# A change to a kernel

A Trainium2 kernel in Tile. Each change is traced through the code before it is run; then its result is given, and at the end why.

## The inputs

From the reference program:

~~~python
kernel_name = 'mk_decoder_preln_d2_seqx_r8_a07fb5'
~~~

The reference program's inputs, by name, type and shape:

~~~text
x: float32 [1, 1024, 128]
ctx_768: float32 [1, 6404, 96]
L0_attn_w_q: float32 [128, 128]
L0_attn_w_k: float32 [128, 128]
L0_attn_w_v: float32 [128, 128]
L0_attn_w_o: float32 [128, 128]
L0_xattn_wq: float32 [128, 128]
L0_xattn_bq: float32 [128]
L0_xattn_wk: float32 [96, 128]
L0_xattn_bk: float32 [128]
L0_xattn_wv: float32 [96, 128]
L0_xattn_bv: float32 [128]
L0_xattn_wo: float32 [128, 128]
L0_xattn_bo: float32 [128]
L0_ffn_rw1: float32 [128, 512]
L0_ffn_rb1: float32 [512]
L0_ffn_rw2: float32 [512, 8]
L0_ffn_rb2: float32 [8]
L0_ffn_W1: float32 [8, 128, 512]
L0_ffn_b1: float32 [8, 512]
L0_ffn_W2: float32 [8, 512, 128]
L0_ffn_b2: float32 [8, 128]
L1_attn_Wq: float32 [128, 128]
L1_attn_bq: float32 [128]
L1_attn_Wdown: float32 [128, 32]
L1_attn_bdown: float32 [32]
L1_attn_Wup: float32 [32, 256]
L1_attn_bup: float32 [256]
L1_attn_Wout: float32 [128, 128]
L1_attn_bout: float32 [128]
L1_xattn_w_q: float32 [128, 1024]
L1_xattn_w_kv: float32 [96, 2048]
L1_xattn_w_out: float32 [1024, 128]
L1_xattn_b_out: float32 [128]
L1_ffn_Wg: float32 [128, 8]
L1_ffn_bg: float32 [8]
L1_ffn_W1: float32 [8, 128, 512]
L1_ffn_W2: float32 [8, 512, 128]
L1_ffn_W3: float32 [8, 128, 512]
~~~

## The kernel

This version passes the check below. Parts that the changes do not touch are left out, as marked.

~~~python
from collections import deque
from contextlib import ExitStack
import numpy as np
import concourse.bass as bass
import concourse.tile as tile
from concourse import mybir
from concourse.masks import make_identity
FP = mybir.dt.float32
FPR = mybir.dt.float32r
BF = mybir.dt.bfloat16
I32 = mybir.dt.int32
AF = mybir.ActivationFunctionType
ALU = mybir.AluOpType
AX = mybir.AxisListType
PSUM = bass.MemoryType.PSUM
DRAM = bass.MemoryType.DRAM
T = 1024
TH = 512
E = 128
H = 16
HP = 8
DH = 8
SK = 6404
NKT = 51
CTX = 96
NE = 8
FF = 512
NC = FF // 128
EPS = 1e-5
D_LO = 1e-26
D_HI = 1e30
VW = 9 * H
NFLAG = 32
ISQ8 = float(1.0 / np.sqrt(np.float32(8.0)))
NEG = -3.0e38
def ktile(j, s):
    return min(128, s - 128 * j)
class Task:
    def __init__(self, gen):
        self.gen, self.done = gen, False
    def step(self):
        if not self.done:
            try:
                next(self.gen)
            except StopIteration:
                self.done = True
    def finish(self):
        while not self.done:
            self.step()
class Decoder:
    def __init__(self, tc, io, out, exact_max, flags=None):
        self.tc, self.nc, self.io, self.out = tc, tc.nc, io, out
        self.exact = exact_max
        self.flags = flags
        self.nflag = 0
        self.pre = "g_" if exact_max else "f_"
        self.tasks = deque()
    def pool(self, ctx, name, bufs=1, **kw):
        if "space" not in kw:
            kw["reuse_waits"] = "tile"
        return ctx.enter_context(self.tc.tile_pool(name=self.pre + name, bufs=bufs, **kw))
    def mm(self, out, lhsT, rhs, start=True, stop=True, **kw):
        self.nc.tensor.matmul(out=out, lhsT=lhsT, rhs=rhs, start=start, stop=stop, **kw)
    def sc(self, name="sc"):
        return self.ps.tile([128, 2, 512], FP, name=name, tag="sc")
    def bank(self, name="acc"):
        return self.pa.tile([128, 512], FP, name=name, tag="acc")
    def wk(self, i, name, dtype=FP):
        return self.wkp.tile([128, TH], dtype, name=name, tag=f"s{i}")
    def spawn(self, gen):
        t = Task(gen)
        self.tasks.append(t)
        return t
    def tick(self, n=1):
        for _ in range(n):
            while self.tasks and self.tasks[0].done:
                self.tasks.popleft()
            if self.tasks:
                self.tasks[0].step()
    def need(self, *tasks):
        for t in tasks:
            t.finish()
# ... lines 83 to 137 left out
    def chain(self, *gens):
        for g in gens:
            yield from g
    def pause(self, n):
        for _ in range(n):
            yield
    def store(self, h):
        self.nc.sync.dma_start(
            out=self.out.rearrange("o (t p) d -> p (o t) d", p=128)[:, 4 * h:4 * h + 4, :], in_=self.x[h])
    def setup(self, ctx):
# ... lines 148 to 159 left out
        for h in range(2):
            self.x[h] = self.xp.tile([128, 4, E], FP, name="x", tag=f"x{h}")
            (nc.sync if h == 0 else nc.scalar).dma_start(out=self.x[h], in_=xin[:, 4 * h:4 * h + 4, :])
        self.ident = c.tile([128, 128], FP, name="ident")
        make_identity(nc, self.ident)
        self.ones = c.tile([128, 128], FP, name="ones")
        nc.vector.memset(self.ones, 1.0)
        self.onesb = c.tile([128, 128], BF, name="onesb")
        nc.vector.memset(self.onesb, 1.0)
        self.mhalf = c.tile([128, 4], FP, name="mhalf")
        nc.vector.memset(self.mhalf, -0.5)
        self.half = c.tile([128, 1], FP, name="half")
        nc.vector.memset(self.half, 0.5)
        bf = c.tile([128, H, DH], FP, name="blkf")
# ... lines 174 to 178 left out
        self.blk = c.tile([128, 128], BF, name="blk")
        nc.vector.tensor_copy(self.blk, bf.rearrange("p h d -> p (h d)"))
        self.identb = c.tile([128, 128], BF, name="identb")
        nc.vector.tensor_copy(self.identb, self.ident)
        self.tri = c.tile([128, 256], BF, name="tri")
# ... lines 184 to 186 left out
        self.half2 = c.tile([128, 32], BF, name="half2")
# ... lines 188 to 190 left out
    def new_flag(self):
        f = self.flags[:, self.nflag:self.nflag + 1]
        self.nflag += 1
        return f
    def bcast_row(self, pool, ap, n, name):
        t = pool.tile([128, n], FP, name=name)
        self.nc.sync.dma_start(out=t, in_=ap.rearrange("(o d) -> o d", o=1).broadcast_to([128, n]))
        return t
    def load(self, pool, name, shape, eng=None):
        t = pool.tile(shape, FP, name=name)
        (eng or self.nc.sync).dma_start(out=t, in_=self.io[name])
        return t
    def norm_steps(self, h):
        nc = self.nc
        x = self.x[h]
        st = self.lnp.tile([128, 4, 6], FP, name="ln_st", tag=f"st{h}")
        mv = self.lnp.tile([128, 4, 2], FP, name="ln_mv", tag=f"mv{h}")
        ve = self.lnp.tile([128, 4], FP, name="ln_ve", tag=f"ve{h}")
        rs = self.lnp.tile([128, 4], FP, name="ln_rs", tag=f"rs{h}")
        xn = self.lnp.tile([128, 4, E], FP, name="ln_xn", tag=f"xn{h}")
        xT = self.lnp.tile([128, TH], FP, name="ln_xT", tag=f"xT{h}")
        for t in range(4):
            nc.vector.bn_stats(out=st[:, t, :], in_=x[:, t, :])
        for t in range(4):
            nc.vector.bn_aggr(out=mv[:, t, :], in_=st[:, t, :])
        nc.gpsimd.tensor_scalar(ve, mv[:, :, 1], EPS, None, ALU.add)
        nc.gpsimd.tensor_tensor(rs, ve, self.mhalf, ALU.pow)
        yield
        for t in range(4):
            nc.vector.tensor_scalar(xn[:, t, :], x[:, t, :], mv[:, t, 0:1], rs[:, t:t + 1],
                                    ALU.subtract, ALU.mult)
        yield
        tp = self.sc("tp")
        for t in range(4):
            nc.tensor.transpose(tp[:, 0, 128 * t:128 * t + 128], xn[:, t, :], self.ident)
        nc.vector.tensor_copy(xT, tp[:, 0, :])
        self.xn[h], self.xT[h] = xn, xT
        yield
    def split3(self, dst, src, tmp):
        nc = self.nc
        nc.vector.tensor_copy(dst[0], src)
        nc.vector.tensor_tensor(tmp, src, dst[0], ALU.subtract)
        nc.vector.tensor_copy(dst[1], tmp)
        nc.vector.tensor_tensor(dst[2], tmp, dst[1], ALU.subtract)
    def write_q(self, aug, q6):
        dma = self.nc.sync.dma_start
        dma(out=aug[:, 0:6, :], in_=q6)
        dma(out=aug[:, 6:8, :], in_=q6[:, 0:2, :])
    def write_k(self, aug, k4, eng=None):
        dma = (eng or self.nc.sync).dma_start
        n = k4.shape[-1]
        dma(out=aug[:, 0:3, :], in_=k4[:, 0:1, :].broadcast_to([128, 3, n]))
        dma(out=aug[:, 3:6, :], in_=k4[:, 1:4, :])
        dma(out=aug[:, 6:8, :], in_=k4[:, 3:4, :].broadcast_to([128, 2, n]))
    def head_norms(self, src, n, dst):
        sq = self.wkp.tile([128, TH], BF, name="sq", tag="sq")
        self.nc.gpsimd.tensor_tensor(sq[:, 0:n], src, src, ALU.mult)
        t = self.sc("nm")
        self.mm(t[:, 0, 0:n], self.blk, sq[:, 0:n])
        self.nc.vector.tensor_reduce(dst, t[:, 0, 0:n], AX.X, ALU.max)
        return t[:, 0, 0:n]
    def shift_row(self, q2, qmx, kmx, dst):
        nc = self.nc
        s = [self.wkp.tile([128, 1], FP, name=f"sh{i}") for i in range(5)]
        nc.vector.tensor_scalar(s[0], qmx, 1e-30, None, ALU.max)
        nc.vector.tensor_tensor(s[1], kmx, s[0], ALU.mult)
        nc.vector.reciprocal(s[2], s[0])
        nc.vector.tensor_tensor(s[2], kmx, s[2], ALU.mult)
        nc.gpsimd.tensor_tensor(s[3], s[1], self.half, ALU.pow)
        nc.gpsimd.tensor_tensor(s[4], s[2], self.half, ALU.pow)
        nc.vector.tensor_scalar(s[3], s[3], -0.0625, None, ALU.mult)
        nc.vector.tensor_scalar(s[4], s[4], -0.0625, None, ALU.mult)
        nc.vector.tensor_scalar(dst, q2, s[4], s[3], ALU.mult, ALU.add)
    def q_steps(self, L, h, qT, kmx):
        nc = self.nc
        q6 = self.wkp.tile([128, 6, TH], BF, name="q6", tag="q6")
# ... lines 267 to 273 left out
        else:
            mq = self.wkp.tile([128, 1], FP, name="mq", tag="mq")
# ... lines 276 to 280 left out
    def open_l0(self, ctx):
        nc, io = self.nc, self.io
        sp = self.pool(ctx, "l0")
# ... lines 284 to 286 left out
        self.ctxT = kp.tile([CTX + 1, SK], FP, name="ctxT")
# ... lines 288 to 292 left out
        Kt = [kp.tile([128, SK], BF, name=f"kt{i}") for i in range(2)]
        Qt = [kp.tile([128, 2, TH], BF, name=f"qt{i}") for i in range(2)]
# ... lines 295 to 297 left out
        self.a0["ka"] = dp.tile([128, 8, T], BF, name="a0_ka")
        self.x0["ka"] = dp.tile([3, 128, SK], BF, name="x0_ka")
        self.x0["one"] = dp.tile([4, SK // 4], BF, name="x0_one")
        for L in (self.a0, self.x0):
            L["qa"] = [dp.tile([128, 8, TH], BF, name=f"{L['name']}_qa{h}") for h in range(2)]
            L["od"] = [dp.tile([HP, 4, 32, TH], FP, name=f"{L['name']}_od{h}") for h in range(2)]
# ... lines 304 to 314 left out
        self.a0["mx"] = [sp.tile([128, 2], FP, name=f"a0_mx{h}") for h in range(2)]
        self.x0["kmax"] = sp.tile([128, 16], FP, name="x0_kmax")
        self.a0["V"] = [sp.tile([128, 4 * VW + 24], FP, name=f"va{h}") for h in range(2)]
        self.V0 = sp.tile([128, NKT * VW + 24], FP, name="V0")
    def open_a0(self, ctx):
        qp = self.pool(ctx, "a0_q")
        self.a0["Q"] = [qp.tile([128, 4, 2, TH], BF, name=f"qb{i}") for i in range(2)]
    def init_l0(self):
        nc = self.nc
        for n, Q in ((0, self.a0["Q"][0]), (1, self.a0["Q"][1]), (2, self.x0["Q"][0]), (3, self.x0["Q"][1])):
            Q = Q if n < 2 else Q.unsqueeze(1)
# ... lines 326 to 328 left out
        one = self.x0["sp"].tile([4, SK // 4], BF, name="one")
# ... lines 330 to 335 left out
    def v_view(self, V):
        n = V.shape[-1] - 24
        return V[:, 0:n].rearrange("p (t h n) -> p t h n", h=H, n=DH + 1)
    def a0_pre(self, h):
# ... lines 340 to 345 left out
        c10 = L["t2"].tile([128, 10, TH], BF, name="k4", tag="k4")
        r = L["t2"].tile([128, 2, TH], FP, name="kr", tag="kr", bufs=1)
# ... lines 348 to 351 left out
        if not self.exact:
            sq = L["t2"].tile([128, 2, TH], BF, name="ksq", tag="ksq", bufs=1)
# ... lines 354 to 375 left out
        pv = self.sc("pv")
# ... lines 377 to 380 left out
    def k0_steps(self):
# ... lines 382 to 384 left out
        for c in range(nch):
# ... lines 386 to 391 left out
            k4 = L["t2"].tile([128, 3, T], BF, name="k4", tag="k4")
            r = L["t2"].tile([128, T], FP, name="kr", tag="kr", bufs=1)
# ... lines 394 to 396 left out
            if not self.exact:
                sq = L["t2"].tile([128, T], BF, name="ksq", tag="ksq", bufs=1)
# ... lines 399 to 411 left out
        if not self.exact:
            km = L["sp"].tile([128, 1], FP, name="x0_km")
# ... lines 414 to 434 left out
    def x0_pre(self, h):
        nc, L = self.nc, self.x0
        yield from self.norm_steps(h)
        pj = self.sc("pj")
        self.mm(pj[:, 0, :], L["wq"], self.xT[h])
        qT = self.wk(4, "qT")
        nc.vector.tensor_scalar(qT, pj[:, 0, :], L["bq"], None, ALU.add)
        yield
        yield from self.q_steps(L, h, qT, L.get("km"))
# ... lines 444 to 474 left out
    def attend8(self, h, s, causal, L, tick=1, lag=1, ahead=None):
# ... lines 476 to 485 left out
        def fetch(p):
            if p < HP:
                return self.load_ops(L, h, s, p)
            if ahead is not None:
                ahead()
        def offset(j):
            return max(0, 128 * j - TH * h) if causal and j >= 2 else 0
        def scores(i):
# ... lines 494 to 497 left out
            for j in js:
# ... lines 499 to 507 left out
                t = P[(i, j)] = self.pp.tile([128, 2, TH], FP, name="P", tag="P")
                nc.scalar.activation(t[0:kw, :, off:TH], sc[0:kw, :, off:TH], AF.Exp, scale=ISQ8)
        def pv(i):
# ... lines 511 to 525 left out
            if i % npg == npg - 1:
                ae = L["t2"].tile([128, TH], FP, name="ae", tag="ae")
# ... lines 528 to 536 left out
        for i in range(len(groups) - lag, len(groups)):
            pv(i)
    def tail8(self, h, L):
        nc = self.nc
# ... lines 541 to 543 left out
        for r in range(2):
            nc.sync.dma_start(out=dn[r], in_=od[r][:, 8:9, :].broadcast_to([H, DH, TH]))
            nc.sync.dma_start(out=ot[r], in_=od[r][:, 0:8, :])
        base = self.x[h]
        if L["bo"] is not None:
            base = self.wk(4, "xb").rearrange("p (t d) -> p t d", d=E)
            nc.gpsimd.tensor_tensor(base, self.x[h], L["bo"].unsqueeze(1).broadcast_to([128, 4, E]), ALU.add)
        yield from self.pause(3)
        nc.vector.tensor_tensor(dn[0], dn[0], dn[1], ALU.add)
        nc.vector.reciprocal(dn[1], dn[0])
        yield
        nc.vector.tensor_tensor(ot[0], ot[0], ot[1], ALU.add)
        nc.vector.tensor_tensor(ot[0], ot[0], dn[1], ALU.mult)
        yield from self.pause(3)
        t = self.sc("op")
        for k in range(4):
            self.mm(t[:, 0, 128 * k:128 * k + 128], ot[0][:, 128 * k:128 * k + 128], L["wo"])
        xn = self.xp.tile([128, 4, E], FP, name="x", tag=f"x{h}")
        nc.vector.tensor_tensor(xn, base, t[:, 0, :].rearrange("p (t d) -> p t d", d=E), ALU.add)
        self.x[h] = xn
        yield
        self.check_den(dn[0], D_LO, D_HI)
        yield
    def check_den(self, den, lo, hi):
        if self.exact:
            return
        nc = self.nc
        a, b = self.wk(6, "ck_a"), self.wk(7, "ck_b")
        nc.gpsimd.tensor_scalar(a, den, lo, None, ALU.is_ge)
        nc.gpsimd.tensor_scalar(b, den, hi, None, ALU.is_le)
        nc.gpsimd.tensor_tensor(a, a, b, ALU.mult)
        nc.vector.tensor_reduce(self.new_flag(), a, AX.X, ALU.min)
    def max_rows8(self, h, s, causal, Kt, Qt):
        nc = self.nc
        for hh in range(2):
            b = 64 * hh
            m = self.gp.tile([128, 4], FP, name="mx")
            for t in range(4):
                lim = TH * h + 128 * (t + 1) if causal else s
                nch = (lim + 1023) // 1024
                mc = self.gp.tile([128, 8], FP, name="mc")
                for c in range(nch):
# ... lines 586 to 592 left out
                    if causal:
                        src = self.gp.tile([128, 1024], FP, name="msb")
                        nc.scalar.copy(src[:, 0:w], sc[:, 0:w])
                        nc.gpsimd.affine_select(out=src[:, w - 128:w], in_=src[:, w - 128:w], pattern=[[-1, 128]],
                                                compare_op=ALU.is_ge, fill=NEG, base=0, channel_multiplier=1)
                    nc.vector.tensor_reduce(mc[:, c:c + 1], src[:, 0:w], AX.X, ALU.max)
                nc.vector.tensor_reduce(m[:, t:t + 1], mc[:, 0:nch], AX.X, ALU.max)
            self.neg_rows(self.gp, self.gd, m, [Qt[b + 8 * i + 4:b + 8 * i + 5, hh, :] for i in range(3)])
    def neg_rows(self, pool, dpool, m, dst):
        nc = self.nc
        nm = pool.tile([128, 4], FP, name="nm_a")
        tmp = pool.tile([128, 4], FP, name="nm_t")
        s3 = pool.tile([128, 3, 4], BF, name="nm_b")
        f3 = pool.tile([128, 3, 4], FP, name="nm_f")
        nc.vector.tensor_scalar(nm, m, -1.0, None, ALU.mult)
        self.split3([s3[:, i, :] for i in range(3)], nm, tmp)
        nc.vector.tensor_copy(f3, s3)
        tp = self.sc("nmp")
        nc.tensor.transpose(tp[0:12, 0, 0:128], f3.rearrange("p a b -> p (a b)"), self.ident)
        tb = pool.tile([12, 128], BF, name="nm_o")
        nc.vector.tensor_copy(tb, tp[0:12, 0, 0:128])
        d = dpool.tile([12, 128], BF, name="nm_d")
# ... lines 615 to 617 left out
    def gates(self, pool, lg, bias, tri):
# ... lines 619 to 621 left out
        s = pool.tile(s3, FP, name="g_s")
        nc.vector.tensor_tensor(s, lg, bias.unsqueeze(1).broadcast_to(s3), ALU.add)
        gt = pool.tile(sh, FP, name="g_gt")
        ge = pool.tile(sh, FP, name="g_ge")
        sf = s.unsqueeze(2).broadcast_to(sh)
        se = s.unsqueeze(3).broadcast_to(sh)
        nc.vector.tensor_tensor(gt, sf, se, ALU.is_gt)
        nc.vector.tensor_tensor(ge, sf, se, ALU.is_ge)
        nc.vector.tensor_tensor(ge, ge, tri.unsqueeze(1).broadcast_to(sh), ALU.mult)
        nc.vector.tensor_tensor(gt, gt, ge, ALU.max)
        rk = pool.tile(s3, FP, name="g_rk")
        nc.vector.tensor_reduce(rk, gt, AX.X, ALU.add)
        m = pool.tile([128, 4], FP, name="g_m")
        nc.vector.tensor_reduce(m, s, AX.X, ALU.max)
        d = pool.tile(s3, FP, name="g_d")
        nc.vector.tensor_tensor(d, s, m.unsqueeze(2).broadcast_to(s3), ALU.subtract)
        ex = pool.tile(s3, FP, name="g_e")
        nc.scalar.activation(ex, d, AF.Exp)
        nc.vector.scalar_tensor_tensor(ex, rk, 1.5, ex, ALU.is_lt, ALU.mult)
        dn = pool.tile([128, 4], FP, name="g_dn")
        nc.vector.tensor_reduce(dn, ex, AX.X, ALU.add)
        rd = pool.tile([128, 4], FP, name="g_rd")
        nc.vector.reciprocal(rd, dn)
        g = pool.tile(s3, FP, name="gate")
        nc.vector.tensor_tensor(g, ex, rd.unsqueeze(2).broadcast_to(s3), ALU.mult)
        return g
    def tri_mask(self, pool):
        nc = self.nc
        t = pool.tile([128, NE, NE], FP, name="tri")
        nc.gpsimd.memset(t, 1.0)
        nc.gpsimd.affine_select(out=t, in_=t, pattern=[[1, NE], [-1, NE]], compare_op=ALU.is_gt, fill=0.0,
                                base=0, channel_multiplier=0)
        return t
    def gate_T(self, pool, g):
        gp = self.sc("gT")
        for t in range(4):
            self.nc.tensor.transpose(gp[0:NE, 0, 128 * t:128 * t + 128], g[:, t, :], self.ident)
        gT = pool.tile([NE, TH], FP, name="gateT")
        self.nc.vector.tensor_copy(gT, gp[0:NE, 0, :])
        return gT
    def mm3(self, out, w, x, start=True, stop=True):
        self.mm(out, w[0], x[0], start=start, stop=False)
        self.mm(out, w[0], x[1], start=False, stop=False)
        self.mm(out, w[1], x[0], start=False, stop=stop)
    def split_w(self, pool, raw, tag="ws"):
        nc = self.nc
        sp = pool.tile([128, 2] + list(raw.shape[1:]), FPR, name="ws", tag=tag)
        hi, lo = sp[:, 0], sp[:, 1]
        nc.gpsimd.tensor_scalar(hi, raw, 1.0, None, ALU.mult)
        nc.gpsimd.tensor_tensor(lo, raw, hi.bitcast(FP), ALU.subtract)
        return hi, lo
    def gate_rows(self, dpool, gT):
        d = dpool.tile([NE, TH], FP, name="gd", tag="gd")
        self.nc.sync.dma_start(out=d, in_=gT)
        return d
    def untranspose(self, yT, base, dst):
        tp = self.sc("ut")
        for t in range(4):
            self.nc.tensor.transpose(tp[:, 0, 128 * t:128 * t + 128], yT[:, 128 * t:128 * t + 128], self.ident)
        self.nc.vector.tensor_tensor(dst, tp[:, 0, :].rearrange("p (t d) -> p t d", d=E), base, ALU.add)
    def open_ffn0(self, ctx):
        io = self.io
        kw = dict(side="right")
        wp = self.pool(ctx, "f0_w", **kw)
        F = self.f0 = dict(we=self.pool(ctx, "f0_we", bufs=3, **kw), e={}, s={})
        F["dp"] = self.pool(ctx, "f0_d", bufs=2, space=DRAM)
        F["rw1"] = self.load(wp, "f0_rw1", [128, FF])
        F["rw2"] = self.load(wp, "f0_rw2", [128, NC, NE])
        F["bb"] = self.load(wp, "f0_b1", [128, NC + NE * NC])
# ... lines 691 to 697 left out
    def open_ffn0_rest(self, ctx):
        F = self.f0
        F["sp"] = self.pool(ctx, "f0_s", bufs=F["nb"], side="right")
        F["hp"] = self.pool(ctx, "f0_h", bufs=2, side="right")
        F["tp"] = self.pool(ctx, "f0_t", side="right")
    def load0(self, i):
        F = self.f0
        if i >= 2 * NE or (i >= NE and i < NE + F["nb"]) or i in F["e"]:
            return
        e = F["order"][i][1]
        t = F["e"][i] = F["we"].tile([128, 2, FF], FP, name="we", tag="we")
        self.nc.sync.dma_start(out=t[:, 0, :], in_=self.io["f0_W1"][e])
        self.nc.sync.dma_start(out=t[:, 1, :].rearrange("p (c d) -> p c d", d=E),
                               in_=self.io["f0_W2"][e].rearrange("(c p) d -> p c d", p=128))
    def expert0(self, i):
        F = self.f0
        if i >= 2 * NE:
            return
        e = F["order"][i][1]
        if i < NE or i >= NE + F["nb"]:
            if i not in F["s"]:
                self.load0(i)
                F["s"][i] = F["s"][e, "last"] = self.split_w(F["sp"], F["e"].pop(i))
            return F["s"][i]
        return F["s"][e, "last"]
    def ffn0(self, hf, rate):
        nc, F = self.nc, self.f0
        xT, bb, tp, hp = self.xT[hf], F["bb"], F["tp"], F["hp"]
        i0 = NE * hf
        order = [e for h, e in F["order"] if h == hf]
        self.expert0(i0)
        xs = [tp.tile([128, TH], FPR, name=f"xs{i}", tag=f"xs{i}") for i in range(2)]
        nc.scalar.copy(xs[0], xT)
        nc.vector.tensor_tensor(xs[1], xT, xs[0].bitcast(FP), ALU.subtract)
        hr = []
        for c in range(0, NC, 2):
            pj = self.sc("h")
            h = self.pp.tile([128, 2, TH], FP, name="hr", tag="P")
            for i in range(2):
                self.mm(pj[:, i, :], F["rw1"][:, 128 * (c + i):128 * (c + i) + 128], xT)
            for i in range(2):
                nc.scalar.activation(h[:, i, :], pj[:, i, :], AF.Relu, bias=bb[:, c + i:c + i + 1])
                hr.append(h[:, i, :])
            self.tick(rate)
        def hidden(i):
# ... lines 743 to 745 left out
            for c in range(0, NC, 2):
                pj = self.sc("h")
                h = self.pp.tile([128, 2, TH], FP, name="h", tag="P")
                hh, hl = (hp.tile([128, 2, TH], FPR, name=n, tag=f"{n}{c}") for n in ("hh", "hl"))
                for i in range(2):
                    s = slice(128 * (c + i), 128 * (c + i) + 128)
                    self.mm3(pj[:, i, :], [v[:, s] for v in w], xs)
                for i in range(2):
                    b = bb[:, bcol + c + i:bcol + c + i + 1]
                    nc.scalar.activation(hh[:, i, :], pj[:, i, :], AF.Relu, bias=b)
                    nc.scalar.activation(h[:, i, :], pj[:, i, :], AF.Relu, bias=b)
                nc.vector.tensor_tensor(hl, h, hh.bitcast(FP), ALU.subtract)
                out += [(hh[:, i, :], hl[:, i, :]) for i in range(2)]
                self.tick(rate)
            return out
        hs = {0: hidden(0)}
        self.expert0(i0 + 1)
        lg = self.bank("lg")[:, 0:4 * NE].rearrange("p (t e) -> p t e", e=NE)
        for t in range(4):
            for c in range(NC):
                self.mm(lg[:, t, :], hr[c][:, 128 * t:128 * t + 128], F["rw2"][:, c, :], start=c == 0, stop=c == NC - 1)
        g = self.gates(tp, lg, F["rb2"], F["tri"])
        hs[1] = hidden(1)
        gT = self.gate_T(tp, g)
        gd = self.gate_rows(F["dp"], gT)
        acc = tp.tile([128, TH], FP, name="acc", tag="acc")
        G = {}
        def gate(i):
            if i < NE:
                G[i] = tp.tile([128, TH], FP, name="G", tag="G", bufs=3)
                e = order[i]
                nc.sync.dma_start(out=G[i], in_=gd[e:e + 1, :].broadcast_to([128, TH]))
        for i in range(2):
            gate(i)
        for i in range(NE):
            if i and i + 1 < NE:
                hs[i + 1] = hidden(i + 1)
            self.load0(i0 + i + 3)
            self.expert0(i0 + i + 2)
            h = hs.pop(i)
            w = [s[:, 1, :].rearrange("p (c d) -> p c d", d=E) for s in self.expert0(i0 + i)]
            y = self.bank("y")
            for c in range(NC):
                self.mm3(y, [v[:, c, :] for v in w], h[c], start=c == 0, stop=c == NC - 1)
            if i == 0:
                yb = self.bank("yb")
                self.mm(yb, F["b2"], gT)
                nc.scalar.copy(acc, yb)
            gy = self.wk(7, "gy")
            nc.vector.tensor_tensor(gy, y, G.pop(i), ALU.mult)
            nc.vector.tensor_tensor(acc, acc, gy, ALU.add)
            gate(i + 2)
            self.tick(rate)
        xn = self.xp.tile([128, 4, E], FP, name="x", tag=f"x{hf}")
        self.untranspose(acc, self.x[hf], xn)
        self.x[hf] = xn
    def open_attn1(self, ctx):
        io = self.io
        wp = self.pool(ctx, "a1_w")
        A = self.a1 = dict(wp=wp)
        A["tp"] = self.pool(ctx, "a1_t", bufs=1)
        A["bp"] = self.pool(ctx, "a1_b", bufs=1)
        A["lp"] = self.pool(ctx, "a1_l")
        for nme, shp in (("a1_wq", [128, 256]), ("a1_bq", [1, 256]), ("a1_wd", [128, 32]), ("a1_wu", [33, 384]),
                         ("a1_bd", [32, 1]), ("a1_rope", [128, 8, 2, DH]), ("a1_wo", [128, E])):
            A[nme] = self.load(wp, nme, shp)
        A["bo"] = self.bcast_row(wp, io["a1_bo"], E, "a1_bo")
    def attn1(self, hf):
        nc, A = self.nc, self.a1
        tp, bp = A["tp"], A["bp"]
        yield from self.norm_steps(hf)
        xT = self.xT[hf]
        base = A["lp"].tile([128, 4, E], FP, name="xb")
        nc.gpsimd.tensor_tensor(base, self.x[hf], A["bo"].unsqueeze(1).broadcast_to([128, 4, E]), ALU.add)
        lat = A["lp"].tile([33, TH], FP, name="lat")
        nc.gpsimd.memset(lat[32:33, :], 1.0)
        pj = self.sc("pj")
        self.mm(pj[0:32, 0, :], A["a1_wd"], xT)
        nc.vector.tensor_scalar(lat[0:32, :], pj[0:32, 0, :], A["a1_bd"], None, ALU.add)
        xn = self.xp.tile([128, 4, E], FP, name="x", tag=f"x{hf}")
        hg = [128, 8, H, DH]
        hd = [128, 8, DH, H]
        yield
        for t in range(4):
            ts = slice(128 * t, 128 * t + 128)
            pj = self.sc("pj")
            self.mm(pj[:, 0, 0:256], xT[:, ts], A["a1_wq"], stop=False)
            self.mm(pj[:, 0, 0:256], self.ones[0:1, :], A["a1_bq"], start=False)
            self.mm(pj[:, 1, 0:384], lat[:, ts], A["a1_wu"])
            rt = tp.tile([128, 2, 2, E], FP, name="rt")
            rope = A["a1_rope"][:, 4 * hf + t].unsqueeze(2).broadcast_to([128, 2, H, DH])
            for i in range(2):
                nc.vector.tensor_tensor(
                    rt[:, i].rearrange("p c (h d) -> p c h d", d=DH),
                    pj[:, i, 0:256].rearrange("p (c h d) -> p c h d", c=2, d=DH), rope, ALU.mult)
            v = tp.tile([128, E], FP, name="v")
            nc.scalar.copy(v, pj[:, 1, 256:384])
            qk = tp.tile([128, 2, H, DH], FP, name="qk")
            nc.vector.tensor_tensor(qk.rearrange("p i h d -> p i (h d)"), rt[:, :, 0, :], rt[:, :, 1, :], ALU.add)
            yield
            s = tp.tile([128, H, H], FP, name="s")
            for i in range(2):
                hs = slice(8 * i, 8 * i + 8)
                pr = bp.tile(hg, FP, name="pr", tag="pr")
                (nc.gpsimd if i else nc.vector).tensor_tensor(
                    pr, qk[:, 0, hs].unsqueeze(2).broadcast_to(hg), qk[:, 1].unsqueeze(1).broadcast_to(hg), ALU.mult)
                nc.vector.tensor_reduce(s[:, hs], pr, AX.X, ALU.add)
                yield
            m = tp.tile([128, H], FP, name="m")
            nc.vector.tensor_reduce(m, s, AX.X, ALU.max)
            nc.vector.tensor_tensor(s, s, m.unsqueeze(2).broadcast_to([128, H, H]), ALU.subtract)
            e = tp.tile([128, H, H], FP, name="e")
            nc.scalar.activation(e, s, AF.Exp, scale=ISQ8)
            yield
            dn = tp.tile([128, H], FP, name="dn")
            nc.vector.tensor_reduce(dn, e, AX.X, ALU.add)
            rd = tp.tile([128, H], FP, name="rd")
            nc.vector.reciprocal(rd, dn)
            yield
            o = tp.tile([128, H, DH], FP, name="o")
            for i in range(2):
                hs = slice(8 * i, 8 * i + 8)
                pv = bp.tile(hd, FP, name="pv", tag="pv")
                nc.gpsimd.tensor_tensor(
                    pv, e[:, hs].unsqueeze(2).broadcast_to(hd),
                    v.rearrange("p (g d) -> p d g", d=DH).unsqueeze(1).broadcast_to(hd), ALU.mult)
                nc.vector.tensor_reduce(o[:, hs], pv, AX.X, ALU.add)
                yield
            nc.vector.tensor_tensor(o, o, rd.unsqueeze(2).broadcast_to([128, H, DH]), ALU.mult)
            yield
            po = self.sc("po")
            nc.tensor.transpose(po[:, 0, 0:128], o.rearrange("p h d -> p (h d)"), self.ident)
            oT = tp.tile([128, 128], FP, name="oT")
            nc.vector.tensor_copy(oT, po[:, 0, 0:128])
            yield
            self.mm(po[:, 1, 0:E], oT, A["a1_wo"])
            nc.vector.tensor_tensor(xn[:, t, :], base[:, t, :], po[:, 1, 0:E], ALU.add)
            yield
        self.x[hf] = xn
        yield from self.norm_steps(hf)
    def open_x1(self, ctx):
        X = self.x1 = {}
        kw = dict(side="right")
        X["sp"] = self.pool(ctx, "x1_s", **kw)
        X["kp"] = self.pool(ctx, "x1_k", bufs=15, **kw)
        X["vp"] = self.pool(ctx, "x1_v", bufs=3, **kw)
        X["q0"] = self.pool(ctx, "x1_q0", **kw)
        X["wp"] = self.pool(ctx, "x1_w", bufs=2, **kw)
        X["cp"] = self.pool(ctx, "x1_c", bufs=2, **kw)
        X["sm"] = self.pool(ctx, "x1_m", bufs=2, **kw)
        if self.exact:
            X["dp"] = self.pool(ctx, "x1_d", bufs=2, space=DRAM)
        X["bo"] = self.bcast_row(X["sp"], self.io["x1_bo"], E, "x1_bo")
    def xattn1(self, ctx, ca, other):
        nc, io, X = self.nc, self.io, self.x1
        sp, kp, vp, wp, cp, sm = (X[k] for k in ("sp", "kp", "vp", "wp", "cp", "sm"))
        NCH = (SK + 511) // 512
        den = [sp.tile([128, 2, TH], FP, name=f"den{i}") for i in range(2)]
        W, C, K, V, Q, bias, sqs, nk, acc, P, qn = {}, {}, {}, {}, {}, {}, {}, {}, {}, {}, {}
        xacc = [None, None]
        def base(hf):
            xacc[hf] = self.xp.tile([128, 4, E], FP, name="x", tag=f"x{hf}")
            nc.gpsimd.tensor_tensor(xacc[hf], self.x[hf], X["bo"].unsqueeze(1).broadcast_to([128, 4, E]), ALU.add)
        def weights(p):
            t = W[p] = wp.tile([128, 4, 128], FP, name="w", tag="w")
            nc.sync.dma_start(out=t, in_=io["x1_w"][p])
            if not self.exact:
                nk[p] = sm.tile([128, 4], FP, name="nk", tag="nk")
                nc.vector.memset(nk[p], 0.0)
        def ctx_chunk(p, c, tag):
            c %= NCH
            w = min(512, SK - 512 * c)
            t = C[(c, tag)] = cp.tile([CTX, 512], FP, name="cc", tag=tag)
            nc.sync.dma_start(out=t[:, 0:w], in_=io["ctxT"][0:CTX, 512 * c:512 * c + w])
        def key_chunk(p, c):
            w = min(512, SK - 512 * c)
            cx = C.pop((c, "ck"))
            ctx_chunk(p, c + 1, "ck")
            ps = self.sc("pk")
            pk = ps[:, 0, :]
            self.mm(pk[:, 0:w], W[p][0:CTX, 0, :], cx[:, 0:w])
            kt = K[(p, c)] = kp.tile([128, 2, 512], FPR, name="kt", tag="kt")
            for hh in range(2):
                a = slice(64 * hh, 64 * hh + 64)
                b = slice(64 - 64 * hh, 128 - 64 * hh)
                nc.scalar.copy(kt[a, hh, 0:w], pk[a, 0:w])
                nc.vector.tensor_tensor(kt[b, hh, 0:w], pk[a, 0:w], kt[a, hh, 0:w].bitcast(FP), ALU.subtract)
            if self.exact:
                return
            sq = sm.tile([128, 512], BF, name="sq", tag=f"sq{c % 4}", bufs=1)
            nc.scalar.activation(sq[:, 0:w], pk[:, 0:w], AF.Square)
            sqs[c % 4] = (sq, w)
            if c % 4 == 3 or c == NCH - 1:
                n = c % 4 + 1
                pn = ps[:, 1, :]
                for i in range(n):
                    s_, w_ = sqs[i]
                    self.mm(pn[32 * i:32 * i + 32, 0:w_], self.half2, s_[:, 0:w_])
                nc.vector.tensor_reduce(nk[p][0:32 * n, c // 4:c // 4 + 1], pn[0:32 * n, 0:w], AX.X, ALU.max)
        def value_chunk(p, c):
            w = min(512, SK - 512 * c)
            cx = C.pop((c, "cv"))
            ctx_chunk(p, c + 1, "cv")
            pv = self.sc("pv")[:, 0, :].rearrange("p (t d) -> p t d", d=128)
            vt = V[(p, c)] = vp.tile([128, 4, 128], FP, name="vt", tag="vt")
            n = 0
            for i in range((w + 127) // 128):
                kw = min(128, w - 128 * i)
                self.mm(pv[0:kw, i, :], cx[:, 128 * i:128 * i + kw], W[p][0:CTX, 1, :])
                n += kw == 128
            if n:
                nc.vector.tensor_copy(vt[:, 0:n, :], pv[:, 0:n, :])
            if kw < 128:
                nc.vector.tensor_copy(vt[0:kw, n, :], pv[0:kw, n, :])
        def query(p, hh, hf):
            pq = self.sc("pq")[:, 0, :]
# ... lines 962 to 964 left out
            hi = qp.tile([128, TH], FPR, name="qhi", tag=f"hi{hh}{hf}")
            lo = qp.tile([128, TH], FPR, name="qlo", tag=f"lo{hh}{hf}")
            nc.scalar.copy(hi, pq)
            nc.vector.tensor_tensor(lo, pq, hi.bitcast(FP), ALU.subtract)
            Q[(p, hh, hf)] = (hi, lo)
            if self.exact:
                return
            if hh == 0:
                qn[(p, hf)] = sm.tile([128, TH], BF, name="qsq", tag=f"qsq{hf}", bufs=1)
            a = slice(64 * hh, 64 * hh + 64)
            nc.scalar.activation(qn[(p, hf)][a, :], pq[a, :], AF.Square)
        def bound(p, hfs):
            b = sm.tile([128, 2], FP, name="bias", tag=f"bias{hfs[0]}")
# ... lines 978 to 986 left out
            n2 = sm.tile([128, 2], FP, name="n2", tag="n2")
            nc.vector.memset(n2, 0.0)
            nc.vector.tensor_reduce(n2[0:n, 1:2], pn[0:n, 0, :], AX.X, ALU.max)
            nc.vector.tensor_reduce(n2[:, 0:1], nk[p], AX.X, ALU.max)
            tp = pn[0:1, 1, 0:256].rearrange("o (a b) -> o a b", a=2)
            for i in range(2):
                nc.tensor.transpose(tp[:, i, :], n2[:, i:i + 1], self.ident)
            mx = sm.tile([1, 2, 32], FP, name="mx", tag="mx")
            nc.vector.tensor_reduce(mx, tp.rearrange("o a (g r) -> o a r g", g=4), AX.X, ALU.max)
            pr = sm.tile([1, 2], FP, name="pr", tag="pr")
            nc.vector.tensor_tensor(pr, mx[:, 0, 0:2], mx[:, 1, 0:2], ALU.mult)
            nc.gpsimd.tensor_tensor(pr, pr, self.half[0:1, :].broadcast_to([1, 2]), ALU.pow)
            pb = pn[:, 1, 256:258]
            self.mm(pb, self.ones[0:1, :], pr)
            nc.vector.tensor_scalar(b, pb, -0.125, None, ALU.mult)
        sh = {}
        def max_pass(p, hf):
            for hh in range(2):
                t3 = sh[(hh, hf)] = sm.tile([3, TH], BF, name="shr", tag=f"shr{hh}{hf}", bufs=1)
                hi, lo = Q[(p, hh, hf)]
                m = sm.tile([128, 4], FP, name="xm", tag="xm")
                for t in range(4):
                    mc = sm.tile([128, 16], FP, name="xmc", tag="xmc")
# ... lines 1010 to 1018 left out
        def scores(p, j, hfs):
# ... lines 1020 to 1024 left out
            for hh in range(2):
# ... lines 1026 to 1032 left out
                t = P[(p, j, hfs, hh)] = self.pp.tile([128, 2, TH], FP, name="P", tag="P")
                s = slice(hfs[0], hfs[-1] + 1)
                nc.scalar.activation(t[0:kw, s], sc[0:kw, s], AF.Exp, scale=0.125,
                                     bias=bias[(p, hfs[0])][0:kw, hh:hh + 1])
        def pv(p, j, hfs):
            c, i = j // 4, j % 4
            kw = ktile(j, SK)
            for hf in hfs:
                if j == 0:
                    acc[(p, hf)] = self.bank()
                for hh in range(2):
                    self.mm(acc[(p, hf)][64 * hh:64 * hh + 64, :], V[(p, c)][0:kw, i, 64 * hh:64 * hh + 64],
                            P[(p, j, hfs, hh)][0:kw, hf, :], start=j == 0, stop=j == NKT - 1)
            s = slice(hfs[0], hfs[-1] + 1)
            for hh in range(2):
                t = P[(p, j, hfs, hh)]
                if j == 1:
                    nc.vector.tensor_tensor(den[hh][:, s], P[(p, 0, hfs, hh)][:, s], t[:, s], ALU.add)
                elif j > 1:
                    nc.vector.tensor_tensor(den[hh][0:kw, s], den[hh][0:kw, s], t[0:kw, s], ALU.add)
            if j == NKT - 1:
                for hf in hfs:
                    ae = acc[(p, hf, "sb")] = self.wk(hf, "ae")
                    nc.scalar.copy(ae, acc[(p, hf)])
        def finish(p, hf):
            ae = acc[(p, hf, "sb")]
            ps = self.sc("pd")
            for hh in range(2):
                self.mm(ps[64 * hh:64 * hh + 64, 0, :], self.ones[:, 0:64], den[hh][:, hf, :])
            rd = self.wk(2 + hf, "rd")
            nc.vector.reciprocal(rd, ps[:, 0, :])
            nc.vector.tensor_tensor(ae, ae, rd, ALU.mult)
            yield
            self.check_den(rd, 1.0 / D_HI, 1.0 / D_LO)
            yield
            for t in range(4):
                self.mm(ps[:, 1, 128 * t:128 * t + 128], ae[:, 128 * t:128 * t + 128], W[p][:, 3, :])
            nc.vector.tensor_tensor(xacc[hf], xacc[hf], ps[:, 1, :].rearrange("p (t d) -> p t d", d=E), ALU.add)
            yield
        seq = [(0, j, (0,)) for j in range(NKT)] + [(0, j, (1,)) for j in range(NKT)]
# ... lines 1073 to 1083 left out
        for n, (p, j, hfs) in enumerate(seq):
# ... lines 1085 to 1095 left out
            if n:
                pv(*seq[n - 1])
                if seq[n - 1][1] == NKT - 1:
                    for hf in seq[n - 1][2]:
# ... lines 1100 to 1118 left out
            self.tick()
        pv(*seq[-1])
        self.x = xacc
        for hf in range(2):
            self.need(self.spawn(finish(HP - 1, hf)))
    def open_ffn1(self, ctx):
        nc, io = self.nc, self.io
        wp = self.pool(ctx, "f1_w")
        F = self.f1 = dict(we=self.pool(ctx, "f1_we", bufs=2), e={}, s={})
        F["dp"] = self.pool(ctx, "f1_d", bufs=2, space=DRAM)
        F["wg"] = self.load(wp, "f1_Wg", [128, NE])
        F["bg"] = self.bcast_row(wp, io["f1_bg"], NE, "f1_bg")
        F["tri"] = self.tri_mask(wp)
        F["order"] = [(0, e) for e in range(NE)] + [(1, (e + NE - 4) % NE) for e in range(NE)]
        F["nb"] = 4
        for i in range(2):
            self.load1(i)
    def open_ffn1_rest(self, ctx):
        F = self.f1
        kw = dict(side="right")
        F["sp"] = self.pool(ctx, "f1_s", bufs=F["nb"], **kw)
        F["hp"] = self.pool(ctx, "f1_h", bufs=2, **kw)
        F["tp"] = self.pool(ctx, "f1_t", bufs=2, **kw)
    def load1(self, i):
        F = self.f1
        if i >= 2 * NE or (i >= NE and i < NE + F["nb"]) or i in F["e"]:
            return
        e = F["order"][i][1]
        t = F["e"][i] = F["we"].tile([128, 3, FF], FP, name="we", tag="we")
        self.nc.sync.dma_start(out=t[:, 0, :], in_=self.io["f1_W1"][e])
        self.nc.sync.dma_start(out=t[:, 1, :], in_=self.io["f1_W3"][e])
        self.nc.sync.dma_start(out=t[:, 2, :].rearrange("p (c d) -> p c d", d=E),
                               in_=self.io["f1_W2"][e].rearrange("(c p) d -> p c d", p=128))
    def expert1(self, i):
        F = self.f1
        if i >= 2 * NE:
            return
        e = F["order"][i][1]
        if i < NE or i >= NE + F["nb"]:
            if i not in F["s"]:
                self.load1(i)
                F["s"][i] = F["s"][e, "last"] = self.split_w(F["sp"], F["e"].pop(i))
            return F["s"][i]
        return F["s"][e, "last"]
    def ffn1(self, hf):
        nc, F = self.nc, self.f1
        xT, xtok, tp, hp = self.xT[hf], self.xn[hf], F["tp"], F["hp"]
        i0 = NE * hf
        order = [e for h, e in F["order"] if h == hf]
        base = tp.tile([128, 4, E], FP, name="xb")
        nc.gpsimd.tensor_tensor(base, self.x[hf], xtok, ALU.add)
        lg = self.bank("lg")[:, 0:4 * NE].rearrange("p (t e) -> p t e", e=NE)
        for t in range(4):
# ... lines 1172 to 1177 left out
        X = {}
        def inputs(i):
            if i >= NE:
                return
            G = tp.tile([128, TH], FP, name="G", tag="G", bufs=2)
            e = order[i]
            nc.sync.dma_start(out=G, in_=gd[e:e + 1, :].broadcast_to([128, TH]))
            x = self.wk(6 + i % 2, "xg")
            nc.vector.tensor_tensor(x, xT, G, ALU.mult)
            xs = X[i] = [tp.tile([128, TH], FPR, name=f"xs{k}", tag=f"xs{k}") for k in range(2)]
            nc.scalar.copy(xs[0], x)
            nc.vector.tensor_tensor(xs[1], x, xs[0].bitcast(FP), ALU.subtract)
        def hidden(i):
            w = self.expert1(i0 + i)
            xs = X.pop(i)
            out = []
            for c in range(0, NC, 2):
                ab = []
                for k in range(2):
                    ps = self.sc("ab")
                    for m in range(2):
                        s = slice(128 * (c + m), 128 * (c + m) + 128)
                        self.mm3(ps[:, m, :], [v[:, k, s] for v in w], xs)
                    ab.append(ps)
                sg = self.pp.tile([128, 2, TH], FP, name="sg", tag="P")
                nc.scalar.activation(sg, ab[0], AF.Silu)
                h = self.pp.tile([128, 2, TH], FP, name="h", tag="P")
                nc.vector.tensor_tensor(h, sg, ab[1], ALU.mult)
                hh, hl = (hp.tile([128, 2, TH], FPR, name=n, tag=f"{n}{c}") for n in ("hh", "hl"))
                nc.scalar.copy(hh, h)
                nc.vector.tensor_tensor(hl, h, hh.bitcast(FP), ALU.subtract)
                out += [(hh[:, m, :], hl[:, m, :]) for m in range(2)]
            return out
        inputs(0)
        inputs(1)
        self.expert1(i0 + 1)
        hs = {0: hidden(0)}
        for i in range(NE):
            self.load1(i0 + i + 3)
            self.expert1(i0 + i + 2)
            inputs(i + 2)
            if i + 1 < NE:
                hs[i + 1] = hidden(i + 1)
            h = hs.pop(i)
            w = [s[:, 2, :].rearrange("p (c d) -> p c d", d=E) for s in self.expert1(i0 + i)]
            for c in range(NC):
                self.mm3(y, [v[:, c, :] for v in w], h[c], start=i == 0 and c == 0,
                         stop=i == NE - 1 and c == NC - 1)
        yT = tp.tile([128, TH], FP, name="yT")
        nc.scalar.copy(yT, y)
        xn = self.xp.tile([128, 4, E], FP, name="x", tag=f"x{hf}")
        self.untranspose(yT, base, xn)
        self.x[hf] = xn
def layouts(inp):
# ... lines 1232 to 1234 left out
    d["x"] = a["x"]
    d["ctxT"] = c(np.concatenate([a["ctx_768"][0].T, np.ones((1, SK), a["x"].dtype)]))
    d["a0_w"] = c(np.stack([a["L0_attn_w_q"].T, a["L0_attn_w_k"].T, a["L0_attn_w_v"].T,
                           a["L0_attn_w_o"].T], axis=1))
# ... lines 1239 to 1264 left out
    for p in range(HP):
        s = slice(128 * p, 128 * p + 128)
        w[p, :CTX, 0] = wkv[:, s]
        w[p, :CTX, 1] = wkv[:, 1024:][:, s]
# ... lines 1269 to 1275 left out
def rope_tables():
    inv = np.float32(1.0) / np.float32(10000.0) ** (np.arange(0, DH, 2, dtype=np.float32) / np.float32(DH))
    fr = (np.arange(T, dtype=np.float32)[:, None] * inv[None]).astype(np.float32)
    co, si = np.cos(fr), np.sin(fr)
    one = np.concatenate([co, co, -si, si], axis=1).reshape(8, 128, 2, DH).transpose(1, 0, 2, 3)
    return np.ascontiguousarray(one.astype(np.float32))
def decoder_kernel(tc, io, out):
    nc = tc.nc
    with ExitStack() as ctx:
        fp = ctx.enter_context(tc.tile_pool(name="flags", bufs=1))
        flags = fp.tile([128, NFLAG], FP, name="flags")
        nc.vector.memset(flags, 1.0)
        Decoder(tc, io, out, False, flags).run()
        with tc.tile_pool(name="flag_ps", bufs=1, space=PSUM) as pp:
            mn = fp.tile([128, 1], FP, name="mn")
            nc.vector.tensor_reduce(mn, flags, AX.X, ALU.min)
            bad = fp.tile([128, 1], FP, name="bad")
            nc.vector.tensor_scalar(bad, mn, -1.0, 1.0, ALU.mult, ALU.add)
            one = fp.tile([128, 1], FP, name="one")
            nc.vector.memset(one, 1.0)
            t = pp.tile([1, 1], FP, name="t")
            nc.tensor.matmul(out=t, lhsT=bad, rhs=one, start=True, stop=True)
            cnt = fp.tile([1, 1], I32, name="cnt")
# ... lines 1299 to 1302 left out
def kernel(**inputs):
# ... lines 1304 to 1307 left out
    io = {n: nc.dram_tensor(f"in_{n}", a.shape, mybir.dt.from_np(a.dtype), kind="ExternalInput").ap()
          for n, a in arrays.items()}
    arrays = {f"in_{n}": a for n, a in arrays.items()}
    out = nc.dram_tensor("out_0", (1, T, E), FP, kind="ExternalOutput").ap()
# ... lines 1312 to 1316 left out
~~~

## The check

Each version is built for the chip and then run in the instruction-level simulator with its race detector on. The run must end, and the outputs must be finite and agree with the reference within bounds. A version can fail by a data race, a semaphore race, a deadlock, NaN or inf, wrong values, a read of memory that it has not written, or a refusal by the build. The simulator fills memory that was never written with NaN and refuses most reads of bytes that still belong to an earlier tile. Tile gives a tile its slot at its first write; tiles of one tag take their slots in the order in which the code first writes them, while other ready work may be reordered; a deadlock over slots is found when the kernel is built.

## Change 1, to the kernel above

~~~diff
--- before.py
+++ after.py
@@ -663,12 +663,17 @@
         self.mm(out, w[0], x[0], start=start, stop=False)
         self.mm(out, w[0], x[1], start=False, stop=False)
         self.mm(out, w[1], x[0], start=False, stop=stop)
-    def split_w(self, pool, raw, tag="ws"):
+    def split_w(self, pool, raw, soon):
         nc = self.nc
-        sp = pool.tile([128, 2] + list(raw.shape[1:]), FPR, name="ws", tag=tag)
+        sp = pool.tile([128, 2] + list(raw.shape[1:]), FPR, name="ws", tag="ws")
         hi, lo = sp[:, 0], sp[:, 1]
-        nc.gpsimd.tensor_scalar(hi, raw, 1.0, None, ALU.mult)
-        nc.gpsimd.tensor_tensor(lo, raw, hi.bitcast(FP), ALU.subtract)
+        for k in range(raw.shape[1]):
+            if soon:
+                nc.scalar.copy(hi[:, k], raw[:, k])
+                nc.vector.tensor_tensor(lo[:, k], raw[:, k], hi[:, k].bitcast(FP), ALU.subtract)
+            else:
+                nc.gpsimd.tensor_tensor(hi[:, k], raw[:, k], self.ones[:, 0:1].broadcast_to([128, FF]), ALU.mult)
+                nc.gpsimd.tensor_tensor(lo[:, k], raw[:, k], hi[:, k].bitcast(FP), ALU.subtract)
         return hi, lo
     def gate_rows(self, dpool, gT):
         d = dpool.tile([NE, TH], FP, name="gd", tag="gd")
@@ -717,7 +722,7 @@
         if i < NE or i >= NE + F["nb"]:
             if i not in F["s"]:
                 self.load0(i)
-                F["s"][i] = F["s"][e, "last"] = self.split_w(F["sp"], F["e"].pop(i))
+                F["s"][i] = F["s"][e, "last"] = self.split_w(F["sp"], F["e"].pop(i), i < 2)
             return F["s"][i]
         return F["s"][e, "last"]
     def ffn0(self, hf, rate):
@@ -772,7 +777,7 @@
         G = {}
         def gate(i):
             if i < NE:
-                G[i] = tp.tile([128, TH], FP, name="G", tag="G", bufs=3)
+                G[i] = tp.tile([128, TH], FP, name="G", tag="G", bufs=2)
                 e = order[i]
                 nc.sync.dma_start(out=G[i], in_=gd[e:e + 1, :].broadcast_to([128, TH]))
         for i in range(2):
@@ -825,8 +830,9 @@
         xn = self.xp.tile([128, 4, E], FP, name="x", tag=f"x{hf}")
         hg = [128, 8, H, DH]
         hd = [128, 8, DH, H]
-        yield
-        for t in range(4):
+        qks, vs, es, rds, os = {}, {}, {}, {}, {}
+        yield from self.pause(2)
+        def project(t):
             ts = slice(128 * t, 128 * t + 128)
             pj = self.sc("pj")
             self.mm(pj[:, 0, 0:256], xT[:, ts], A["a1_wq"], stop=False)
@@ -838,49 +844,72 @@
                 nc.vector.tensor_tensor(
                     rt[:, i].rearrange("p c (h d) -> p c h d", d=DH),
                     pj[:, i, 0:256].rearrange("p (c h d) -> p c h d", c=2, d=DH), rope, ALU.mult)
-            v = tp.tile([128, E], FP, name="v")
+            v = vs[t] = tp.tile([128, E], FP, name="v", tag="v", bufs=2)
             nc.scalar.copy(v, pj[:, 1, 256:384])
-            qk = tp.tile([128, 2, H, DH], FP, name="qk")
+            qk = qks[t] = tp.tile([128, 2, H, DH], FP, name="qk", tag="qk", bufs=2)
             nc.vector.tensor_tensor(qk.rearrange("p i h d -> p i (h d)"), rt[:, :, 0, :], rt[:, :, 1, :], ALU.add)
-            yield
+        def probs(t):
+            qk = qks.pop(t)
             s = tp.tile([128, H, H], FP, name="s")
-            for i in range(2):
+            for i in (1, 0):
                 hs = slice(8 * i, 8 * i + 8)
-                pr = bp.tile(hg, FP, name="pr", tag="pr")
+                pr = bp.tile(hg, FP, name="pr", tag="pr", bufs=2)
                 (nc.gpsimd if i else nc.vector).tensor_tensor(
                     pr, qk[:, 0, hs].unsqueeze(2).broadcast_to(hg), qk[:, 1].unsqueeze(1).broadcast_to(hg), ALU.mult)
-                nc.vector.tensor_reduce(s[:, hs], pr, AX.X, ALU.add)
+                if i:
+                    pr1 = pr
+                else:
+                    nc.vector.tensor_reduce(s[:, hs], pr, AX.X, ALU.add)
                 yield
+            nc.vector.tensor_reduce(s[:, 8:16], pr1, AX.X, ALU.add)
+            yield
             m = tp.tile([128, H], FP, name="m")
             nc.vector.tensor_reduce(m, s, AX.X, ALU.max)
             nc.vector.tensor_tensor(s, s, m.unsqueeze(2).broadcast_to([128, H, H]), ALU.subtract)
-            e = tp.tile([128, H, H], FP, name="e")
+            e = es[t] = tp.tile([128, H, H], FP, name="e")
             nc.scalar.activation(e, s, AF.Exp, scale=ISQ8)
             yield
+        def mix(t):
+            e, v = es.pop(t), vs.pop(t)
+            o = os[t] = tp.tile([128, H, DH], FP, name="o", tag="o", bufs=2)
+            pvs = []
+            for i in range(2):
+                hs = slice(8 * i, 8 * i + 8)
+                pv = bp.tile(hd, FP, name="pv", tag="pr", bufs=2)
+                nc.gpsimd.tensor_tensor(
+                    pv, e[:, hs].unsqueeze(2).broadcast_to(hd),
+                    v.rearrange("p (g d) -> p d g", d=DH).unsqueeze(1).broadcast_to(hd), ALU.mult)
+                pvs.append(pv)
             dn = tp.tile([128, H], FP, name="dn")
             nc.vector.tensor_reduce(dn, e, AX.X, ALU.add)
             rd = tp.tile([128, H], FP, name="rd")
             nc.vector.reciprocal(rd, dn)
             yield
-            o = tp.tile([128, H, DH], FP, name="o")
+            yield
             for i in range(2):
-                hs = slice(8 * i, 8 * i + 8)
-                pv = bp.tile(hd, FP, name="pv", tag="pv")
-                nc.gpsimd.tensor_tensor(
-                    pv, e[:, hs].unsqueeze(2).broadcast_to(hd),
-                    v.rearrange("p (g d) -> p d g", d=DH).unsqueeze(1).broadcast_to(hd), ALU.mult)
-                nc.vector.tensor_reduce(o[:, hs], pv, AX.X, ALU.add)
+                nc.vector.tensor_reduce(o[:, 8 * i:8 * i + 8], pvs[i], AX.X, ALU.add)
                 yield
             nc.vector.tensor_tensor(o, o, rd.unsqueeze(2).broadcast_to([128, H, DH]), ALU.mult)
             yield
+        def out(t):
             po = self.sc("po")
-            nc.tensor.transpose(po[:, 0, 0:128], o.rearrange("p h d -> p (h d)"), self.ident)
+            nc.tensor.transpose(po[:, 0, 0:128], os.pop(t).rearrange("p h d -> p (h d)"), self.ident)
             oT = tp.tile([128, 128], FP, name="oT")
             nc.vector.tensor_copy(oT, po[:, 0, 0:128])
             yield
             self.mm(po[:, 1, 0:E], oT, A["a1_wo"])
             nc.vector.tensor_tensor(xn[:, t, :], base[:, t, :], po[:, 1, 0:E], ALU.add)
             yield
+        project(0)
+        yield
+        for t in range(4):
+            yield from probs(t)
+            if t < 3:
+                project(t + 1)
+            if t:
+                yield from out(t - 1)
+            yield from mix(t)
+        yield from out(3)
         self.x[hf] = xn
         yield from self.norm_steps(hf)
     def open_x1(self, ctx):
@@ -1157,7 +1186,7 @@
         if i < NE or i >= NE + F["nb"]:
             if i not in F["s"]:
                 self.load1(i)
-                F["s"][i] = F["s"][e, "last"] = self.split_w(F["sp"], F["e"].pop(i))
+                F["s"][i] = F["s"][e, "last"] = self.split_w(F["sp"], F["e"].pop(i), i < 2)
             return F["s"][i]
         return F["s"][e, "last"]
     def ffn1(self, hf):
~~~

### Trace

1. Hunks in order.
- `split_w`: loops over `k`; with `soon` ScalarE writes `hi[:, k]` (FPR) and VectorE `lo[:, k]`; otherwise GpSimd does both, with `self.ones[:, 0:1]` broadcast to `[128, FF]`. Tag "ws".
- `expert0`: passes `i < 2` as `soon`.
- `ffn0.gate`: tag "G" from 3 to 2 slots.
- `attn1` head: dicts, `pause(2)`, loop body becomes `project(t)`.
- `attn1` body: tags "v", "qk", "o" get 2 slots; "pr" gets 2 slots and also holds `pv`; tag "pv" goes; `probs`, `mix`, `out`; PSUM tag "sc" for `pj` and `po`; new pipelined loop.
- `expert1`: passes `i < 2`.

2. `split_w` shapes. `raw` is `[128, 2, FF]` in `load0` and `[128, 3, FF]` in `load1`. `sp` is `[128, 2, 2, 512]` or `[128, 2, 3, 512]`, so `hi[:, k]` and `raw[:, k]` are both `[128, 512]`, equal to the broadcast `[128, FF]`. `k` runs 0..1 or 0..2 and covers every plane. Both callers pass the new third argument; the old default tag was also "ws".

3. `split_w` operands. All are SBUF, so GpSimd touches no PSUM. `self.ones` is written by `nc.vector.memset(self.ones, 1.0)` in `setup`, before any split. `nc.scalar.copy` into an FPR tile and a VectorE subtract into FPR reading `.bitcast(FP)` are the forms of `nc.scalar.copy(xs[0], xT)` and the line after it; all inputs start at partition 0, one quadrant. A GpSimd `tensor_tensor` with FP inputs and FPR output is the form of the `lo` line; the stride-0 free input is the form of `self.half[0:1, :].broadcast_to([1, 2])`. Does the value change? `raw*1.0` written as FPR gives `hi`, and `lo = raw - hi` is taken from the stored `hi`, so `hi + lo` reproduces `raw` up to the rounding of `lo` whichever engine rounds. The two GpSimd ops work partition by partition, so no core reads another core's output.

4. Can the `soon` split block ScalarE or VectorE on a "ws" slot? `soon` holds only for i = 0, 1: the first two tiles of tag "ws" in the pool. `f1_s` has `nb = 4` slots, so both are free. For ffn0 `F["nb"]` is set in lines left out; `hs[1] = hidden(1)` precedes the `y` matmuls of expert 0 and `expert0(i0 + 2)` precedes them too, so three splits are live in the unchanged order and the first two find free slots. `expert0(0)` waits on the `we` DMA. For hf = 1, i0 = 8 and `soon` is false.

5. "G" with 2 slots. `gate(0)`, `gate(1)` take slots A and B. Trip i=0: `gy = y * G.pop(0)` reads A, then `gate(2)` writes A. Trip 3: reads G3 (B), `gate(5)` takes B. Trip 5: `gate(7)` takes B; trips 6, 7 allocate nothing. The release of G[i] is traced before `gate(i + 2)`. Does the waiting DMA on the sync queue block something `gy` needs? `gy(i)` needs `y(i)`, whose weights come from `load0` calls traced earlier; later DMAs (`load0(i0+i+4)`, ticked tasks) are not its inputs. Second half: G0 and G1 wait for `gy(6)`, `gy(7)` of the first half, both traced earlier. No cycle forms.

6. Slots in `attn1`, trace order: project0; probs0, project1, mix0; probs1, project2, out0, mix1; probs2, project3, out1, mix2; probs3, out2, mix3; out3.
- "qk": qk(t) is last read in probs(t), before project(t+1); one or two live.
- "v": v(t+1) is written in project(t+1) while v(t) waits for mix(t). v2 is written after mix0 read v0. Peak 2, slots 2.
- "o": o(t) first written in mix(t) at the reduce, after out(t-1) has read o(t-1). Peak within 2; o3 read in `out(3)`.
- `e` (1 slot): e(t) written at the end of probs(t); e(t-1) last read in mix(t-1), earlier.
- `s`, `m`, `rt`, `dn`, `rd`, `oT` (1 slot): each is written and last read inside one helper.

7. Tag "pr", 2 slots. `hg` and `hd` both hold 8·16·8 = 1024 fp32 = 4096 bytes per partition, so two slots equal the old "pr" plus "pv": no growth. probs(t): `pr` i=1 (GpSimd) slot A, `pr` i=0 (VectorE) slot B, reduce of B into `s[:, 0:8]`, reduce of `pr1` (A) into `s[:, 8:16]`. Both released. mix(t): pv0 and pv1 take A and B, then the two reduces release them. probs(t+1) follows those reduces in trace order. On VectorE the `pr` i=0 write at t+1 needs a slot freed by the mix(t) reduces, which need only pv0, pv1 from GpSimd, already holding slots. Never three live.

8. Coverage and values. `s` halves 0:8 and 8:16 are both written before `tensor_reduce(m, s, ...)`. `pr1` is bound at i=1, the first trip. `o[:, 0:8]` and `o[:, 8:16]` come from `pvs[0]`, `pvs[1]`, built from `e[:, hs]` with the same `hs`. `rd` is from the same `e`. `xn[:, t, :]` is written for t = 0, 1, 2 in the loop (`out(t - 1)` for t = 1..3) and t = 3 by `out(3)`. `project` holds no `yield`, so the plain call traces it at once. `os` is a local dict; no module of that name is imported.

9. PSUM tag "sc". `pj` is allocated and fully read (`rt`, `v`) inside `project` with no yield. `po` is held over one yield in `out`, as before the change, and is not live when the next `pj` is taken: project(t+1) comes before out(t-1), and out ends before mix. VectorE reads bank 1 of `pj` for `rt[:, 1]` and ScalarE reads bank 1 for `v`; the Trainium skill, "PSUM — Partial Sum Buffer", calls that pair a collision when unsynchronised, and Tile serialises same-bank accesses of two engines within one tile. Each VectorE op has one PSUM input.

10. Interleaving. `run` is left out. `tick` steps only `self.tasks[0]`, so `attn1(0)` and `attn1(1)` do not interleave through it, and `need` drains whatever yields remain. Yields per t: formerly 10, now 4 + 5 + 2 = 11, so the task ends a few ticks later; `finish` covers that wherever `need` is called.

11. Space. Growth is one more slot each for `v` (512 bytes), `qk` (1024) and `o` (512): 2048 bytes per partition in `a1_t`. "G" gives back 2048 bytes in `f0_t`, on the other side of SBUF. The total cannot be formed from the printed lines.

12. Weighing. No slot count is exceeded, every read has a prior write, and the arithmetic is unchanged. The remaining risks are the 2 KiB growth of `a1_t` and the later end of the `attn1` task. The riskiest new access is the write of `G[i + 2]` into a reused slot, closed by `nc.vector.tensor_tensor(gy, y, G.pop(i), ALU.mult)` standing before `gate(i + 2)`; next is the shared "pr" tag, closed by the `pr1` reduce preceding mix. The version is expected to pass.

Verdict before the run: it passes the check (chance of passing: 80 in 100).

### Result

The version passed the check.

## Why change 1 passed

A near version was refused by the build:

~~~text
AssertionError: tensor_tensor on nc.gpsimd: max with in0 dt.float32, in1 dt.float32 and out dt.float32r has no Pool-engine datapath: with a floating-point out the Pool engine runs only pow, or add, subtract and mult on floating-point inputs (neuron-cc: NCC_IBIR766 "the Pool engine only supports pow/add/subtract/mult for float TensorTensor", or NCC_IXCG966 / NCC_IXCG083 when in0 is a 32- or 64-bit integer); use nc.vector.tensor_tensor
  line 122, in run: self.ffn0(0, 1)
  line 789, in ffn0: self.expert0(i0 + i + 2)
  line 725, in expert0: F["s"][i] = F["s"][e, "last"] = self.split_w(F["sp"], F["e"].pop(i), i < 2)
[cut]
~~~

From that version to this one:

~~~diff
--- before.py
+++ after.py
@@ -673,5 +673,5 @@
                 nc.vector.tensor_tensor(lo[:, k], raw[:, k], hi[:, k].bitcast(FP), ALU.subtract)
             else:
-                nc.gpsimd.tensor_tensor(hi[:, k], raw[:, k], raw[:, k], ALU.max)
+                nc.gpsimd.tensor_tensor(hi[:, k], raw[:, k], self.ones[:, 0:1].broadcast_to([128, FF]), ALU.mult)
                 nc.gpsimd.tensor_tensor(lo[:, k], raw[:, k], hi[:, k].bitcast(FP), ALU.subtract)
         return hi, lo
~~~

The place most exposed is the `else` branch of `split_w`, where `hi[:, k]` now comes from a GpSimd `tensor_tensor` in place of the former `tensor_scalar`. The deciding rule comes from the build's message: with a floating-point output the Pool engine runs `tensor_tensor` only with pow, add, subtract or mult.

The near version copied `raw` with `nc.gpsimd.tensor_tensor(hi[:, k], raw[:, k], raw[:, k], ALU.max)`. The message names exactly that form: "max with in0 dt.float32, in1 dt.float32 and out dt.float32r has no Pool-engine datapath". It came from `self.expert0(i0 + i + 2)` in `self.ffn0(0, 1)`. On the first trip that is `expert0(2)`, the first call with `i < 2` false.

This version multiplies by `self.ones[:, 0:1].broadcast_to([128, FF])` with `ALU.mult`, an allowed operation. `nc.vector.memset(self.ones, 1.0)` in `setup` writes that operand, so `hi` is `raw` rounded to FPR. The `lo` line uses `ALU.subtract`, also allowed.

The two-slot tags hold by trace order. `G.pop(i)` is read before `gate(i + 2)`, and the reduce of `pr1` precedes both `pv` writes in `mix`. Behaviour on a chip: not run.

The trace in hindsight. Steps 3, 5 and 7 decided the forecast. Step 3 cleared the GpSimd line by its dtypes and broadcast form and never tested the ALU operation, which the near version's refusal shows to be the binding rule. Step 12 ranked the "G" and "pr" slots above that line.

Step 4 inferred the ffn0 slot count, since `F["nb"]` is left out. Step 10 rested on the unseen `run`. Step 11 could form no space total. The pass settles the 2048-byte growth of `a1_t` and the later end of the `attn1` task, for the build and the simulator only.

To carry over. When a change rewrites an operation as `nc.gpsimd.tensor_tensor` with a floating-point output, check the ALU operation itself as well as the dtypes and shapes: the build accepts only pow, add, subtract and mult there.
